# A change to a kernel

A Trainium2 kernel in Tile for eight cores. Each change is traced through the code before it is run; then its result is given, and at the end why.

## The inputs

From the reference program:

~~~python
kernel_name = 'mk_cond_seq_d1_seqx_r4_8a4a62'
~~~

The reference program's inputs, by name, type and shape, before any split over the cores:

~~~text
x: bfloat16 [16, 256, 256]
cond_1024: bfloat16 [16, 256]
L0_cond_adaln_mamba_w: bfloat16 [256, 768]
L0_cond_adaln_mamba_b: bfloat16 [768]
L0_cond_adaln_mlp_w: bfloat16 [256, 768]
L0_cond_adaln_mlp_b: bfloat16 [768]
L0_cond_mlp_w1: bfloat16 [256, 512]
L0_cond_mlp_w2: bfloat16 [256, 512]
L0_cond_mlp_w3: bfloat16 [512, 256]
L0_cond_fwd_in_w: bfloat16 [256, 1024]
L0_cond_fwd_xproj_w: bfloat16 [512, 640]
L0_cond_fwd_dt_bias: bfloat16 [512]
L0_cond_fwd_A_log: bfloat16 [512, 64]
L0_cond_fwd_D: bfloat16 [512]
L0_cond_fwd_out_w: bfloat16 [512, 256]
L0_cond_bwd_in_w: bfloat16 [256, 1024]
L0_cond_bwd_xproj_w: bfloat16 [512, 640]
L0_cond_bwd_dt_bias: bfloat16 [512]
L0_cond_bwd_A_log: bfloat16 [512, 64]
L0_cond_bwd_D: bfloat16 [512]
L0_cond_bwd_out_w: bfloat16 [512, 256]
~~~

## The kernel

This version passes the check below. Lines that stand in the diff are not repeated here, as marked.

~~~python
from concourse import mybir
BF = mybir.dt.bfloat16
F32 = mybir.dt.float32
ALU = mybir.AluOpType
ACTF = mybir.ActivationFunctionType
ENG = mybir.EngineType
EPS = 1e-5
PRE = "L0_cond_"
DIRS = ("fwd", "bwd")
T = 512
L = 256
TC = 8
def input_shard_spec():
    ax = ("core_a", "core_b", "hbm")
    return {"x": (ax, None, None), "cond_1024": (ax, None)}
def kernel(tc, ins, outs):
    nc = tc.nc
    W = {k[len(PRE):]: v[:] for k, v in ins.items() if k.startswith(PRE)}
    x, cond, out = ins["x"][:], ins["cond_1024"][:], outs[0][:]
    with tc.sbuf_pool(name="const", bufs=1) as cp:
        IJ = cp.tile([128, 3, 128], BF, name="IJ")
        M16 = cp.tile([128, 16], BF, name="M16")
        maskq = cp.tile([128, 4], F32, name="maskq")
        M64 = cp.tile([128, 64], BF, name="M64")
        ones = cp.tile([1, 128], BF, name="ones")
        nc.gpsimd.memset(IJ[:], 0.0)
        def diag(ap, n, base, step):
            nc.gpsimd.affine_select(out=ap, in_=ap, pattern=[[step, n]], compare_op=ALU.not_equal, fill=1.0, base=base, channel_multiplier=1)
        diag(IJ[:, 0, :], 128, 0, -1)
        diag(IJ[:, 1, 0:64], 64, -63, 1)
        diag(IJ[:, 1, 64:128], 64, -127, 1)
        diag(IJ[:, 2, 64:128], 64, 0, -1)
        diag(IJ[:, 2, 0:64], 64, -64, -1)
        m16f = cp.tile([128, 16], F32, name="m16f")
        nc.vector.tensor_reduce(out=m16f[:], in_=IJ[:, 0, :].rearrange("p (l j) -> p j l", j=16), axis=mybir.AxisListType.X, op=ALU.add)
        nc.vector.tensor_copy(out=M16[:], in_=m16f[:])
        nc.vector.tensor_tensor(out=M64[:], in0=IJ[:, 0, 0:64], in1=IJ[:, 0, 64:128], op=ALU.add)
        nc.vector.tensor_reduce(out=maskq[:], in_=M64[:].rearrange("p (q e) -> p q e", q=4), axis=mybir.AxisListType.X, op=ALU.add)
        nc.gpsimd.memset(ones[:], 1.0)
        mhalf = cp.tile([128, 4], F32, name="mhalf")
        nc.gpsimd.memset(mhalf[:], -0.5)
# ... lines 42 to 48 stand in the diff
            dtX[d] = cp.tile([128, 8, 64], BF, name=f"dtX_{d}")
            dtY[d] = cp.tile([128, 8, L], BF, name=f"dtY_{d}")
            Ut[d] = cp.tile([128, 4, 512], BF, name=f"Ut_{d}")
            Ax[d] = cp.tile([128, 4, 8, 64], BF, name=f"Ax_{d}")
# ... lines 53 to 61 stand in the diff
        CH = [TC] * 31 + [7]
        CT0 = [1 + sum(CH[:c]) for c in range(len(CH))]
        CHUNK = [0] + [c for c, n in enumerate(CH) for _ in range(n)]
        GN = [8 // n for n in CH]
        NB = [16 // g for g in GN]
        END = [sum(NB[:c + 1]) for c in range(len(CH))]
        ORDER = [(c, f, g0) for c in range(len(CH)) for f in range(2) for g0 in range(0, 8, GN[c])]
# ... lines 69 to 75 stand in the diff
            def make_B(d, tb, h, lo, hi, eng):
                if lo == 0:
                    Bx[d, tb, h] = ep.tile([128, 32, 64], BF, name=f"Bx_{d}", bufs=2)
# ... lines 79 to 91 stand in the diff
                    return
                c, f, g0 = ORDER[emitted]
                emitted += 1
                d, n = DIRS[f], CH[c]
                G = GN[c]
                if g0 == 0:
                    A[d, c] = ep.tile([128, TC, 512], BF, name=f"A_{d}", bufs=3)
                ag = get() if get else psA.tile([128, 512], F32, name="arg")
                for g in range(G):
                    for q in range(4):
                        for b in range(2):
                            R = slice((1 - b) * 64, (2 - b) * 64)
                            o = ag[b * 64:b * 64 + 64, g * 64 * n:(g + 1) * 64 * n].rearrange("p (t q e) -> p q t e", q=4, e=16)[:, q]
                            nc.tensor.matmul(o, lhsT=Ax[d][R, q, g0 + g, :], rhs=E[d, c][R, g0 + g, 0:n, :], start=True, stop=True)
                o = A[d, c][:, 0:n].rearrange("p t (g j e) -> p g j t e", g=4, j=2)[:, g0 % 4:g0 % 4 + G, g0 // 4]
                nc.scalar.activation(out=o, in_=ag[:, 0:G * n * 64].rearrange("p (g t e) -> p g t e", g=G, t=n), func=ACTF.Exp, scale=-1.0)
# ... lines 108 to 114 stand in the diff
                adr[s] = ep.tile([1, 256], BF, name=f"adr_{s}")
            for d in DIRS:
                inz[d] = ep.tile([128, 2, 512], BF, name=f"inz_{d}")
                xpw[d] = ep.tile([128, 4, 640], BF, name=f"xpw_{d}")
                hT[d] = ep.tile([128, 2, 4, 2, 64], BF, name=f"hT_{d}")
                cb[d] = ep.tile([128, 4], F32, name=f"cb_{d}")
# ... lines 121 to 127 stand in the diff
                    o = ps[:, 2 * c:2 * c + 2]
                    for k in range(2):
                        nc.tensor.matmul(o, lhsT=adw[s][:, k, c * 128:(c + 1) * 128], rhs=cT[:, k, :], start=(k == 0), stop=(k == 1))
                pv = ps[:, 0:8].rearrange("p (c b) -> p c b", c=4)
                nc.vector.tensor_tensor(out=m[:], in0=pv, in1=adT[s][:].unsqueeze(2).to_broadcast([128, 4, 2]), op=ALU.add)
                nc.vector.tensor_scalar(out=m[:, 2:4, :], in0=m[:, 2:4, :], scalar1=1.0, scalar2=None, op0=ALU.add)
            def gate(s, g):
                ps = psA.tile([128, 512], F32, name="arg")
                for k in range(2):
                    nc.tensor.matmul(ps[:, :256], lhsT=cB[:, k].rearrange("p b i -> p (b i)"), rhs=adw[s][:, k, 512:768], start=(k == 0), stop=False)
                nc.tensor.matmul(ps[:, :256], lhsT=ones[:], rhs=adr[s][:], start=False, stop=True)
                nc.scalar.activation(out=g[:], in_=ps[:, :256], func=ACTF.Copy)
            def zproj(ps, d, m):
                for k in range(2):
                    nc.tensor.matmul(ps[:], lhsT=inz[d][:, k, m * 128:(m + 1) * 128], rhs=hT[d][:, k].rearrange("p a b t -> p (a b t)"), start=(k == 0), stop=(k == 1))
                nc.vector.tensor_copy(out=sz[d][:, m, :], in_=ps[:])
            def c_state(ps, d, lo, hi):
                for tb in range(lo, hi):
                    for b in range(2):
                        nc.tensor.matmul(ps[b * 64:(b + 1) * 64, tb * 64:(tb + 1) * 64], lhsT=bc[d][:, tb, 64:128], rhs=IJ[:, 0, b * 64:(b + 1) * 64], start=True, stop=True)
                nc.vector.tensor_copy(out=CT[d][:, lo * 64:hi * 64], in_=ps[:, lo * 64:hi * 64])
            def u_tok(ps, d, tb):
                for m in range(4):
# ... lines 151 to 157 stand in the diff
                def load(eng, dst, src):
                    eng.dma_start(out=dst, in_=src)
                def kp(w):
                    return w.rearrange("(k p) n -> p k n", p=128)
                c2 = pp.tile([2, 256], BF, name="c2")
# ... lines 163 to 168 stand in the diff
                load(nc.scalar, c2[:], cond)
                load(nc.sync, adw["mamba"][:], kp(W["adaln_mamba_w"]))
                load(nc.scalar, adT["mamba"][:], W["adaln_mamba_b"][0:512].rearrange("(k p) -> p k", p=128))
                for d in DIRS:
                    load(nc.sync, alog[d][:], kp(W[f"{d}_A_log"]))
                for d in DIRS:
                    load(nc.sync, inx[d][:], kp(W[f"{d}_in_w"][:, 0:512]))
# ... lines 176 to 184 stand in the diff
                load(nc.sync, adT["mlp"][:], W["adaln_mlp_b"][0:512].rearrange("(k p) -> p k", p=128))
                for d in DIRS:
# ... lines 187 to 199 stand in the diff
                xn = pp.tile([128, 4, 256], BF, name="xn")
                ps = misc()
                for k in range(2):
                    nc.tensor.matmul(ps[:, 2 * k:2 * k + 2], lhsT=c2[:, k * 128:(k + 1) * 128], rhs=IJ[0:2, 2, 64:66], start=True, stop=True)
                for k in range(4):
                    nc.vector.bn_stats(out=st[:, k, :], in_=xt[:, k, :])
                    nc.vector.bn_aggr(out=mv[:, k, :], in_=st[:, k, :])
                nc.vector.tensor_scalar(out=rs[:], in0=mv[:, :, 1], scalar1=EPS, scalar2=None, op0=ALU.add)
                nc.gpsimd.tensor_tensor(out=rs[:], in0=rs[:], in1=mhalf[:], op=ALU.pow)
                nc.vector.tensor_copy(out=cT[:], in_=ps[:, 0:4].rearrange("p (k b) -> p k b", k=2))
                for d in DIRS:
                    dtbf[d] = pp.tile([128, 4], F32, name=f"dtbf_{d}")
                    nc.vector.tensor_copy(out=dtbf[d][:], in_=dtb[d][:])
                m1 = pp.tile([128, 4, 2], F32, name="m1")
                warm(10)
                modvec(misc(), "mamba", m1)
                for k in range(4):
                    nc.vector.tensor_scalar(out=xn[:, k, :], in0=xt[:, k, :], scalar1=mv[:, k, 0:1], scalar2=rs[:, k:k + 1], op0=ALU.subtract, op1=ALU.mult)
                Ae = {d: pp.tile([128, 4, 64], BF, name=f"Ae_{d}") for d in DIRS}
                for d in DIRS:
                    nc.scalar.activation(out=Ae[d][:], in_=alog[d][:], func=ACTF.Exp)
                nc.scalar.preload_act_table(ACTF.Silu)
                warm(4)
                for f, d in enumerate(DIRS):
                    for dm in range(2):
                        ps = misc()
                        for tb in range(4):
                            o = (tb, 3 - tb)[f]
                            nc.tensor.matmul(ps[:, o * 128:(o + 1) * 128], lhsT=xn[:, tb, dm * 128:(dm + 1) * 128], rhs=IJ[:, f, :], start=True, stop=True)
                        for bp in range(2):
                            o = hT[d][:, dm, :, bp, :]
                            i_ = ps[:].rearrange("p (k b i) -> p k b i", k=4, b=2)[:, :, bp, :]
                            if bp == 0:
                                nc.vector.tensor_scalar(out=o, in0=i_, scalar1=m1[:, 2 + dm, bp:bp + 1], scalar2=m1[:, dm, bp:bp + 1], op0=ALU.mult, op1=ALU.add)
# ... lines 234 to 265 stand in the diff
                    nc.vector.tensor_copy(out=bc[d][:, lo:hi].rearrange("p a b -> p (a b)"), in_=ps[:, lo * 128:hi * 128])
                def permute0(d):
                    ps = misc()
                    for g in range(8):
                        tok = dt[d][:, g % 4, 0:128].rearrange("p (b i) -> p b i", b=2)
                        for b in range(2):
                            nc.tensor.matmul(ps[(1 - b) * 64:(2 - b) * 64, g * 64:(g + 1) * 64], lhsT=IJ[:, 0, (g // 4) * 64:(g // 4 + 1) * 64], rhs=tok[:, b, :], start=True, stop=True)
# ... lines 273 to 327 stand in the diff
            ):
                def outer(d, t):
                    H[d, t] = ps1.tile([128, 512], F32, name=f"H_{d}")
                    tb, tt = divmod(t, 64)
                    h, i = divmod(tt, 32)
                    for b in range(2):
                        q = slice(b * 64, b * 64 + 64)
                        nc.tensor.matmul(H[d, t][b * 64:b * 64 + 64, :], lhsT=Bx[d, tb, h][q, i, :], rhs=Ut[d][q, tb, :], start=True, stop=(t == 0))
                def cterm(t, f):
# ... lines 337 to 352 stand in the diff
                pend = [(t, f) for t in range(1, L) for f in range(2)]
                hold = 0
                pe = act = 0.0
                def can_c(n):
                    return hold == 0 and pend and 2 * pend[0][0] + pend[0][1] <= n
                def next_c():
                    nonlocal hold, pe, act
# ... lines 360 to 368 stand in the diff
                    nonlocal pe, act
                    bank()
                    pe += 0.26
                    act += 0.478
                def unit(t, f, goal, own):
                    nonlocal hold, pe, act
                    n = 2 * t + f
                    pe = max(0.0, pe - 0.602)
# ... lines 377 to 383 stand in the diff
                    elif lag >= 6:
                        nC = 2
                    elif not can_c(n):
                        nA = 1 if act < 0.6 else 0
                    elif lag >= 2 and pe < 0.35:
# ... lines 389 to 394 stand in the diff
                    own()
                    for _ in range(nA):
                        if can_a(t):
                            next_a()
                    if emitted == len(ORDER) and ends and pe < 0.5:
                        fn, args = ends.pop(0)
                        fn(*args)
                        pe += 0.53
                def late_pool():
                    for d in DIRS:
                        put_C(d, 0, 1)
                        make_B(d, 0, 1, 0, 32, nc.gpsimd)
# ... lines 407 to 412 stand in the diff
                    modvec(psA.tile([128, 512], F32, name="arg"), "mlp", m2)
                ends = [(gate, ("mamba", g1)), (modvec2, ()), (gate, ("mlp", g2))]
                gated = False
# ... lines 416 to 422 stand in the diff
                                nc.sync.dma_start_transpose(out=Ut[e][:, 1:4, m * 128:(m + 1) * 128], in_=u[e][:, m, 128:512])
                    if t == 100:
                        late_misc()
                    while emitted < END[CHUNK[t]]:
                        bank()
                    for f, d in enumerate(DIRS):
                        tmp = TMP[d, t] = sp.tile([128, 512], BF, name=f"tmp_{d}", bufs=8)
                        c = CHUNK[t]
                        i = t - CT0[c]
                        nc.vector.tensor_tensor(out=tmp[:], in0=H[d, t - 1][:], in1=A[d, c][:, i, :], op=ALU.mult)
                        if t + 1 < L:
                            for b in range(2):
                                q = slice(b * 64, b * 64 + 64)
                                nc.tensor.matmul(H[d, t][q, :], lhsT=IJ[q, 0, b * 64:b * 64 + 64], rhs=tmp[q, :], start=False, stop=True)
                        goal = END[c] + (NB[c + 1] * (2 * i + f + 1) // (2 * CH[c]) if c + 1 < len(CH) else 0)
                        unit(t, f, goal, (lambda: outer(d, t + 1)) if t + 2 < L else lambda: None)
                        if emitted == len(ORDER) and not gated:
                            gated = True
                            for e in DIRS:
                                nc.scalar.activation(out=sz[e][:], in_=sz[e][:], func=ACTF.Silu)
                while pend:
                    next_c()
                for fn, args in ends:
                    fn(*args)
        with (
            tc.sbuf_pool(name="tail", bufs=1, reuse_waits="tile") as tp,
            tc.psum_pool(name="psT", bufs=8, reuse_waits="tile") as ps2,
        ):
            def tmisc():
                return ps2.tile([128, 512], F32, name="tmisc")
            w1 = tp.tile([128, 2, 512], BF, name="w1")
            w2 = tp.tile([128, 2, 512], BF, name="w2")
            w3 = tp.tile([128, 4, 256], BF, name="w3")
            nc.sync.dma_start(out=w1[:], in_=W["mlp_w1"].rearrange("(k p) n -> p k n", p=128))
            nc.sync.dma_start(out=w2[:], in_=W["mlp_w2"].rearrange("(k p) n -> p k n", p=128))
            nc.sync.dma_start(out=w3[:], in_=W["mlp_w3"].rearrange("(k p) n -> p k n", p=128))
            for d in DIRS:
                yg[d] = tp.tile([128, 4, T], BF, name=f"yg_{d}")
            ob = tp.tile([128, 4, 256], BF, name="ob")
            x1 = tp.tile([128, 4, 256], F32, name="x1")
            x1g = tp.tile([128, 4, 256], F32, name="x1g")
            xn2 = tp.tile([128, 4, 256], BF, name="xn2")
            h2 = tp.tile([128, 2, 4, 128], BF, name="h2")
            gT = tp.tile([128, 4, 4, 128], BF, name="gT")
            ft = tp.tile([128, 4, 256], F32, name="ft")
            KS = (1, 2, 0, 3)
            fins = [tp.tile([128, 256], BF, name=f"fin{n}") for n in range(4)]
            everys = [tp.tile([128, 8, 256], BF, name=f"every{n}") for n in range(4)]
            def mixer(k):
                for f, d in ((1, "bwd"), (0, "fwd")):
                    tb = (k, 3 - k)[f]
                    ps = tmisc()
                    for dg in range(4):
# ... lines 476 to 482 stand in the diff
                tb = 3 - k
                ps = tmisc()
                for dg in range(4):
                    nc.tensor.matmul(ps[:, :256], lhsT=yg["bwd"][:, dg, tb * 128:(tb + 1) * 128], rhs=ow["bwd"][:, dg, :], start=(dg == 0), stop=(dg == 3))
                nc.scalar.activation(out=ob[:, tb, :], in_=ps[:, :256], func=ACTF.Copy)
                ps = tmisc()
                for dg in range(4):
                    nc.tensor.matmul(ps[:, :256], lhsT=yg["fwd"][:, dg, k * 128:(k + 1) * 128], rhs=ow["fwd"][:, dg, :], start=(dg == 0), stop=False)
                nc.tensor.matmul(ps[:, :256], lhsT=IJ[:, 1, :], rhs=ob[:, tb, :], start=False, stop=True)
                nc.vector.tensor_tensor(out=x1g[:, k, :], in0=ps[:, :256], in1=g1[:], op=ALU.mult)
                nc.gpsimd.tensor_tensor(out=x1[:, k, :], in0=x1g[:, k, :], in1=xt[:, k, :], op=ALU.add)
            def norm(ks):
                st = tp.tile([128, 2, 6], F32, name="st2", bufs=2)
                mv = tp.tile([128, 2, 2], F32, name="mv2", bufs=2)
                rs = tp.tile([128, 2, 2], F32, name="rs2", bufs=2)
                for j, k in enumerate(ks):
                    nc.vector.bn_stats(out=st[:, j, :], in_=x1[:, k, :])
                    nc.vector.bn_aggr(out=mv[:, j, :], in_=st[:, j, :])
                nc.vector.tensor_scalar(out=rs[:, :, 0], in0=mv[:, :, 1], scalar1=EPS, scalar2=None, op0=ALU.add)
                nc.gpsimd.tensor_tensor(out=rs[:, :, 0], in0=rs[:, :, 0], in1=mhalf[:, 0:2], op=ALU.pow)
                nc.vector.scalar_tensor_tensor(out=rs[:, :, 1], in0=mv[:, :, 0], scalar=-1.0, in1=rs[:, :, 0], op0=ALU.mult, op1=ALU.mult)
                for j, k in enumerate(ks):
                    nc.scalar.activation(out=xn2[:, k, :], in_=x1[:, k, :], func=ACTF.Identity, scale=rs[:, j, 0:1], bias=rs[:, j, 1:2])
            def modulate(ks):
                for dm in range(2):
                    ps = tmisc()
                    for j, k in enumerate(ks):
                        nc.tensor.matmul(ps[:, j * 128:(j + 1) * 128], lhsT=xn2[:, k, dm * 128:(dm + 1) * 128], rhs=IJ[:, 0, :], start=True, stop=True)
                    n = KS.index(ks[0])
                    for bp in range(2):
                        s = slice(bp * 64, bp * 64 + 64)
                        o, i_ = h2[:, dm, n:n + 2, s], ps[:, 0:256].rearrange("p (k t) -> p k t", k=2)[:, :, s]
                        if bp == 0:
                            nc.vector.tensor_scalar(out=o, in0=i_, scalar1=m2[:, 2 + dm, 0:1], scalar2=m2[:, dm, 0:1], op0=ALU.mult, op1=ALU.add)
                        else:
                            nc.scalar.activation(out=o, in_=i_, func=ACTF.Identity, scale=m2[:, 2 + dm, 1:2], bias=m2[:, dm, 1:2])
            def mlp(n):
                for m in range(4):
                    ps = tmisc()
                    for w, o in ((w1, ps[:, 0:256]), (w2, ps[:, 256:512])):
                        for k in range(2):
                            nc.tensor.matmul(o, lhsT=w[:, k, m * 128:(m + 1) * 128], rhs=h2[:, k, n:n + 2].rearrange("p a b -> p (a b)"), start=(k == 0), stop=(k == 1))
                    sg1 = tp.tile([128, 256], BF, name="sg1", bufs=4)
                    nc.scalar.activation(out=sg1[:], in_=ps[:, 0:256], func=ACTF.Silu)
                    nc.vector.tensor_tensor(out=gT[:, m, n:n + 2].rearrange("p a b -> p (a b)"), in0=ps[:, 256:512], in1=sg1[:], op=ALU.mult)
            def final(n):
                ps = tmisc()
                for m in range(4):
                    nc.tensor.matmul(ps[:, :256], lhsT=gT[:, m, n, :], rhs=w3[:, m, :], start=(m == 0), stop=(m == 3))
                nc.vector.tensor_tensor(out=ft[:, n, :], in0=ps[:, :256], in1=g2[:], op=ALU.mult)
                eng = nc.vector if n == 3 else nc.gpsimd
                eng.tensor_tensor(out=fins[n][:], in0=ft[:, n, :], in1=x1[:, KS[n], :], op=ALU.add)
            mixer(1)
            mixer(2)
            outproj(1)
            outproj(2)
            mixer(0)
            norm((1, 2))
            mixer(3)
            modulate((1, 2))
            outproj(0)
            outproj(3)
            mlp(0)
            norm((0, 3))
            final(0)
            final(1)
            modulate((0, 3))
            mlp(2)
            final(2)
            final(3)
            orow = out.rearrange("(r two) (k p) d -> two k p r d", two=2, p=64)
            with tc.collective(replica_groups=[list(range(8))], shared_outs=[e[:] for e in everys], sems=4) as cc:
                sems = list(cc.sems)
                for n in range(4):
                    cc.remote_dma_broadcast_einops(everys[n][:], fins[n][:], remote_sem=sems[n], repeat="R p f -> S p R f")
                for n in range(4):
                    cc.wait_inc(sems[n], 16, acquire=[everys[n][:]])
            for n, k in enumerate(KS):
                for bp in range(2):
                    eng = (nc.sync, nc.scalar)[bp]
                    eng.dma_start(out=orow[bp, k], in_=everys[n][bp * 64:bp * 64 + 64, :, :])
~~~

## The check

Each version is built for the chip and then run in the instruction-level simulator with its race detector on. The run must end, and the outputs must be finite and agree with the reference within bounds. A version can fail by a data race, a semaphore race, a deadlock, NaN or inf, wrong values, a read of memory that it has not written, or a refusal by the build. The simulator fills memory that was never written with NaN and refuses most reads of bytes that still belong to an earlier tile. Tile gives a tile its slot at its first write; tiles of one tag take their slots in the order in which the code first writes them, while other ready work may be reordered; a deadlock over slots is found when the kernel is built.

## Change 1, to the kernel above

~~~diff
--- before.py
+++ after.py
@@ -42,7 +42,7 @@
         xt = cp.tile([128, 4, 256], BF, name="xt")
         ow, dD = {}, {}
         dtY = {}
-        xs, sz, dtX, Ut, Ax, dcb, yg, ysb, CT, bc = {}, {}, {}, {}, {}, {}, {}, {}, {}, {}
+        xs, sz, dtX, Ut, Ax, dcb, yg, CT, bc = {}, {}, {}, {}, {}, {}, {}, {}, {}
         for d in DIRS:
             xs[d] = cp.tile([128, 4, T], BF, name=f"xs_{d}")
             sz[d] = cp.tile([128, 4, T], BF, name=f"sz_{d}")
@@ -53,9 +53,10 @@
             dcb[d] = cp.tile([128, 4, 128], BF, name=f"dcb_{d}")
             CT[d] = cp.tile([128, L], BF, name=f"CT_{d}")
             bc[d] = cp.tile([128, 4, 128], BF, name=f"bc_{d}")
-            ysb[d] = cp.tile([128, 4, 512], BF, name=f"ysb_{d}")
             dD[d] = cp.tile([128, 4, 128], BF, name=f"dD_{d}")
             ow[d] = cp.tile([128, 4, 256], BF, name=f"ow_{d}")
+        ysb = cp.tile([128, 8, 512], BF, name="ysb")
+        Psel = cp.tile([128, 2, 2, 128], BF, name="Psel")
         g1 = cp.tile([128, 256], F32, name="g1")
         g2 = cp.tile([128, 256], F32, name="g2")
         m2 = cp.tile([128, 4, 2], F32, name="m2")
@@ -69,7 +70,7 @@
         Bx, E, A, Y, H, TMP, Cx = {}, {}, {}, {}, {}, {}, {}
         with (
             tc.sbuf_pool(name="early", bufs=1) as ep,
-            tc.psum_pool(name="psA", bufs=2) as psA,
+            tc.psum_pool(name="psA", bufs=3) as psA,
             tc.manual_schedule(engines={ENG.PE, ENG.DVE, ENG.Activation, ENG.Pool}),
         ):
             emitted = 0
@@ -79,13 +80,14 @@
                 n = hi - lo
                 eng.tensor_tensor(out=Bx[d, tb, h][:, lo:hi], in0=bc[d][:, tb, 0:64].unsqueeze(1).to_broadcast([128, n, 64]), in1=M64[:, 32 * h + lo:32 * h + hi].unsqueeze(2).to_broadcast([128, n, 64]), op=ALU.mult)
             def put_C(d, tb, h):
-                view = Cx[d, h][:].rearrange("p (t s) -> p t s", s=65)[:, :, 32 * h]
+                view = Cx[d, h][:].rearrange("p (t s) -> p t s", s=65)[:, :, 32 * DIRS.index(d)]
                 t0 = tb * 64 + h * 32
                 nc.gpsimd.tensor_copy(out=view, in_=CT[d][:, t0:t0 + 32])
-            def make_E(d, c, eng):
-                e = E[d, c] = ep.tile([128, 8, TC, 16], BF, name=f"E_{d}", bufs=2)
-                n, t0 = CH[c], CT0[c]
-                eng.tensor_tensor(out=e[:, :, 0:n], in0=(dtX if t0 + n <= 64 else dtY)[d][:, :, t0:t0 + n].unsqueeze(3).to_broadcast([128, 8, n, 16]), in1=M16[:].unsqueeze(1).unsqueeze(1).to_broadcast([128, 8, n, 16]), op=ALU.mult)
+            def make_E(d, c, eng, lo=0, hi=8):
+                if lo == 0:
+                    E[d, c] = ep.tile([128, 8, TC, 16], BF, name=f"E_{d}", bufs=2)
+                n, t0, w = CH[c], CT0[c], hi - lo
+                eng.tensor_tensor(out=E[d, c][:, lo:hi, 0:n], in0=(dtX if t0 + n <= 64 else dtY)[d][:, lo:hi, t0:t0 + n].unsqueeze(3).to_broadcast([128, w, n, 16]), in1=M16[:].unsqueeze(1).unsqueeze(1).to_broadcast([128, w, n, 16]), op=ALU.mult)
             def bank(get=None):
                 nonlocal emitted
                 if emitted >= len(ORDER):
@@ -108,7 +110,7 @@
                 if g0 + G == 8 and c + 2 < len(CH):
                     make_E(d, c + 2, nc.gpsimd)
             cb = {}
-            adw, inx, inz, xpw, alog, dtb, Dk, adT, adr, hT, dtbf = {}, {}, {}, {}, {}, {}, {}, {}, {}, {}, {}
+            adw, inx, inz, xpw, alog, dtb, Dk, adT, adr, hT, dtbf, dtb4 = {}, {}, {}, {}, {}, {}, {}, {}, {}, {}, {}, {}
             for s in ("mamba", "mlp"):
                 adw[s] = ep.tile([128, 2, 768], BF, name=f"adw_{s}")
                 adT[s] = ep.tile([128, 4], BF, name=f"adT_{s}")
@@ -121,7 +123,7 @@
                 Dk[d] = ep.tile([128, 4], BF, name=f"Dk_{d}")
             cT = ep.tile([128, 2, 2], BF, name="cT")
             cB = ep.tile([128, 2, 2, 64], BF, name="cB")
-            dt = ysb
+            dt = {"fwd": ysb[:, 4:8], "bwd": ep.tile([128, 4, T], BF, name="dt_bwd")[:]}
             u = {d: ep.tile([128, 4, T], BF, name=f"u_{d}") for d in DIRS}
             def modvec(ps, s, m):
                 for c in range(4):
@@ -151,7 +153,7 @@
                     nc.tensor.matmul(ps[:, m * 128:(m + 1) * 128], lhsT=u[d][:, m, tb * 128:(tb + 1) * 128], rhs=IJ[:, 0, :], start=True, stop=True)
             with (
                 tc.sbuf_pool(name="pre", bufs=1) as pp,
-                tc.psum_pool(name="psP", bufs=6) as ps0,
+                tc.psum_pool(name="psP", bufs=5) as ps0,
             ):
                 def misc():
                     return ps0.tile([128, 512], F32, name="misc")
@@ -163,6 +165,8 @@
                 for d in DIRS:
                     inx[d] = pp.tile([128, 2, 512], BF, name=f"inx_{d}")
                     alog[d] = pp.tile([128, 4, 64], BF, name=f"alog_{d}")
+                    dtb4[d] = pp.tile([128, 128], BF, name=f"dtb4_{d}")
+                    nc.gpsimd.memset(dtb4[d][:], 0.0)
                     dtb[d] = pp.tile([128, 4], BF, name=f"dtb_{d}")
                 load(nc.sync, xt[0:64], x[0].rearrange("(k p) d -> p k d", p=64))
                 load(nc.scalar, xt[64:128], x[1].rearrange("(k p) d -> p k d", p=64))
@@ -176,9 +180,11 @@
                 for d in DIRS:
                     load(nc.scalar, dtb[d][:], W[f"{d}_dt_bias"].rearrange("(k p) -> p k", p=128))
                 for d in DIRS:
+                    load(nc.scalar, dtb4[d][0:4], W[f"{d}_dt_bias"].rearrange("(k p) -> k p", p=128))
+                for d in DIRS:
+                    load(nc.sync, inz[d][:], kp(W[f"{d}_in_w"][:, 512:1024]))
+                for d in DIRS:
                     load(nc.sync, xpw[d][:], kp(W[f"{d}_xproj_w"]))
-                for d in DIRS:
-                    load(nc.sync, inz[d][:], kp(W[f"{d}_in_w"][:, 512:1024]))
                 load(nc.sync, adw["mlp"][:], kp(W["adaln_mlp_w"]))
                 for s in ("mamba", "mlp"):
                     load(nc.sync, adr[s][:], W[f"adaln_{s}_b"][512:768].unsqueeze(0))
@@ -187,13 +193,19 @@
                     load(nc.sync, Dk[d][:], W[f"{d}_D"].rearrange("(k p) -> p k", p=128))
                 for d in DIRS:
                     load(nc.sync, ow[d][:], kp(W[f"{d}_out_w"]))
-                wz = ysb["fwd"][:, 0, :]
+                wz = ysb[:, 0, :]
                 nc.vector.memset(wz, 0.0)
                 def warm(n, cols=512):
                     ps = misc()
                     for _ in range(n):
                         nc.tensor.matmul(ps[:, 0:cols], lhsT=wz[:, 0:128], rhs=wz[:, 0:cols], start=True, stop=True)
                 warm(8)
+                sel4 = pp.tile([128, 4, 128], BF, name="sel4")
+                nc.gpsimd.tensor_copy(out=sel4[:], in_=IJ[:, 0, 0:4].unsqueeze(2).to_broadcast([128, 4, 128]))
+                nc.gpsimd.memset(Psel[:], 0.0)
+                for f in range(2):
+                    for h in range(2):
+                        nc.gpsimd.tensor_copy(out=Psel[:, f, h].rearrange("p (b h i) -> p b h i", b=2, h=2)[:, :, h], in_=IJ[:, 2].rearrange("p (b h i) -> p b h i", b=2, h=2)[:, :, f])
                 st = pp.tile([128, 4, 6], F32, name="st")
                 mv = pp.tile([128, 4, 2], F32, name="mv")
                 rs = pp.tile([128, 4], F32, name="rs")
@@ -234,32 +246,36 @@
                             else:
                                 nc.scalar.activation(out=o, in_=i_, func=ACTF.Identity, scale=m1[:, 2 + dm, bp:bp + 1], bias=m1[:, dm, bp:bp + 1])
                 warm(3)
-                for d in DIRS:
-                    for m in range(4):
-                        ps = misc()
-                        for k in range(2):
-                            nc.tensor.matmul(ps[:], lhsT=inx[d][:, k, m * 128:(m + 1) * 128], rhs=hT[d][:, k].rearrange("p a b t -> p (a b t)"), start=(k == 0), stop=(k == 1))
-                        nc.scalar.activation(out=xs[d][:, m, :], in_=ps[:], func=ACTF.Silu)
+                def inproj(d, m):
+                    ps = misc()
+                    for k in range(2):
+                        nc.tensor.matmul(ps[:], lhsT=inx[d][:, k, m * 128:(m + 1) * 128], rhs=hT[d][:, k].rearrange("p a b t -> p (a b t)"), start=(k == 0), stop=(k == 1))
+                    nc.scalar.activation(out=xs[d][:, m, :], in_=ps[:], func=ACTF.Silu)
                 def spread_A(d):
                     ps = misc()
                     for jj in range(2):
                         for h in range(2):
                             nc.tensor.matmul(ps[h * 64:(h + 1) * 64, jj * 256:(jj + 1) * 256], lhsT=IJ[:, 0, jj * 64:(jj + 1) * 64], rhs=Ae[d][:].rearrange("p g s -> p (g s)"), start=True, stop=True)
+                    raw = pp.tile([128, 512], BF, name=f"raw_{d}")
+                    nc.vector.tensor_copy(out=raw[:], in_=ps[:])
                     for q in range(4):
-                        nc.vector.tensor_scalar(out=Ax[d][:, q].rearrange("p g s -> p (g s)"), in0=ps[:], scalar1=maskq[:, q:q + 1], scalar2=None, op0=ALU.mult)
-                for d in DIRS:
+                        nc.vector.tensor_scalar(out=Ax[d][:, q].rearrange("p g s -> p (g s)"), in0=raw[:], scalar1=maskq[:, q:q + 1], scalar2=None, op0=ALU.mult)
+                for d in DIRS:
+                    for m in range(4):
+                        inproj(d, m)
                     spread_A(d)
+                zs = [(zproj, (d, m)) for m in range(4) for d in DIRS]
+                for fn, args in zs[0:2]:
+                    fn(misc(), *args)
                 for d in DIRS:
                     for h in range(2):
                         Cx[d, h] = ep.tile([128, 32 * 65], BF, name=f"Cx_{d}{h}")
                         nc.gpsimd.memset(Cx[d, h][:], 0.0)
-                def xproj(d, o, m, lo, hi):
+                def xproj(d, o, m, lo, hi, first=True):
                     for k in range(4):
-                        nc.tensor.matmul(o, lhsT=xpw[d][:, k, m * 128:(m + 1) * 128], rhs=xs[d][:, k, lo:hi], start=(k == 0), stop=(k == 3))
-                def soft(d, m, lo, hi, i_):
-                    nc.scalar.activation(out=dt[d][:, m, lo:hi], in_=i_, func=ACTF.Softplus, bias=dtbf[d][:, m:m + 1])
-                def bc_tok(d, lo, hi):
-                    ps = misc()
+                        nc.tensor.matmul(o, lhsT=xpw[d][:, k, m * 128:(m + 1) * 128], rhs=xs[d][:, k, lo:hi], start=(first and k == 0), stop=(k == 3))
+                def bc_tok(d, lo, hi, ps=None):
+                    ps = ps or misc()
                     for tb in range(lo, hi):
                         for k in range(4):
                             nc.tensor.matmul(ps[:, tb * 128:(tb + 1) * 128], lhsT=xs[d][:, k, tb * 128:(tb + 1) * 128], rhs=xpw[d][:, k, 512:640], start=(k == 0), stop=(k == 3))
@@ -273,55 +289,51 @@
                     nc.vector.tensor_copy(out=dtX[d][:], in_=ps[:].rearrange("p (g t) -> p g t", g=8))
                 for d in DIRS:
                     ps = misc()
+                    nc.tensor.matmul(ps[:], lhsT=dtb4[d][:], rhs=sel4[:].rearrange("p a b -> p (a b)"), start=True, stop=False)
                     for m in range(4):
-                        xproj(d, ps[:, m * 128:(m + 1) * 128], m, 0, 128)
-                    for m in range(4):
-                        soft(d, m, 0, 128, ps[:, m * 128:(m + 1) * 128])
+                        xproj(d, ps[:, m * 128:(m + 1) * 128], m, 0, 128, first=False)
+                    nc.scalar.activation(out=dt[d][:, :, 0:128], in_=ps[:].rearrange("p (m t) -> p m t", m=4), func=ACTF.Softplus)
+                nc.scalar.preload_act_table(ACTF.Exp)
+                def xrest(ps, d, m, on_act):
+                    xproj(d, ps[:, 0:384], m, 128, 512)
+                    o = dt[d][:, m, 128:512]
+                    if on_act:
+                        nc.scalar.activation(out=o, in_=ps[:, 0:384], func=ACTF.Identity, bias=dtbf[d][:, m:m + 1])
+                    else:
+                        nc.vector.tensor_scalar(out=o, in0=ps[:, 0:384], scalar1=dtbf[d][:, m:m + 1], scalar2=None, op0=ALU.add)
+                for d in DIRS:
+                    bc_tok(d, 0, 1)
+                xrest(misc(), "fwd", 0, False)
+                permute0("fwd")
+                make_E("fwd", 0, nc.vector, 0, 2)
+                make_E("fwd", 0, nc.vector, 2, 8)
+                xrest(misc(), "fwd", 1, False)
+                permute0("bwd")
+                make_E("bwd", 0, nc.gpsimd)
+                for d in DIRS:
+                    make_E(d, 1, nc.gpsimd)
+                for d in DIRS:
+                    make_B(d, 0, 0, 0, 8, nc.gpsimd)
+                for d in DIRS:
                     nc.vector.tensor_tensor(out=u[d][:, :, 0:128], in0=dt[d][:, :, 0:128], in1=xs[d][:, :, 0:128], op=ALU.mult)
-                def xrest(d, m):
-                    ps = misc()
-                    xproj(d, ps[:, 0:384], m, 128, 512)
-                    soft(d, m, 128, 512, ps[:, 0:384])
-                for m in range(4):
-                    xrest("fwd", m)
-                for d in DIRS:
-                    permute0(d)
-                    make_E(d, 0, nc.vector)
-                    make_E(d, 1, nc.gpsimd)
-                xrest("bwd", 0)
-                for d in DIRS:
-                    ps = misc()
+                def bc_rest(ps, d):
+                    bc_tok(d, 1, 4, ps)
+                def u_first(ps, d):
                     u_tok(ps, d, 0)
                     nc.vector.tensor_copy(out=Ut[d][:, 0, :], in_=ps[:])
-                xrest("bwd", 1)
-                for d in DIRS:
-                    bc_tok(d, 0, 1)
-                    make_B(d, 0, 0, 0, 8, nc.vector)
-                xrest("bwd", 2)
-                xrest("bwd", 3)
-                def cb_tok(d):
-                    bc_tok(d, 1, 4)
-                for d in DIRS:
-                    for jj in range(2):
-                        for b in range(2):
-                            src = dt[d][jj * 64:jj * 64 + 64].rearrange("p g (k b i) -> p (g k) b i", b=2, i=64)[:, :, b, :]
-                            dst = dtY[d][(1 - b) * 64:(2 - b) * 64, jj * 4:jj * 4 + 4, :].rearrange("p g (k i) -> p (g k) i", i=64)
-                            nc.sync.dma_start(out=dst, in_=src)
-                side = [(cb_tok, (d,)) for d in DIRS] + [(c_state, (d, 0, 4)) for d in DIRS] + [(zproj, (d, m)) for m in range(4) for d in DIRS]
-                for n in range(END[0]):
+                def first_pool(ps):
+                    for d in DIRS:
+                        put_C(d, 0, 0)
+                        make_B(d, 0, 0, 8, 32, nc.gpsimd)
+                side = [(xrest, ("fwd", 2, True)), (xrest, ("fwd", 3, False)), (u_first, ("fwd",)), (u_first, ("bwd",)), (xrest, ("bwd", 0, True)), (bc_rest, ("fwd",)), (xrest, ("bwd", 1, False)), (bc_rest, ("bwd",)), (c_state, ("fwd", 0, 4)), (c_state, ("bwd", 0, 4)), (first_pool, ()), (xrest, ("bwd", 2, True)), (xrest, ("bwd", 3, False))] + zs[2:]
+                for n in range(12):
                     bank(misc)
-                    for _ in range(3 if n == 1 else 1 if n > 1 else 0):
+                    for _ in range(2 if n % 2 else 1):
                         if side:
                             fn, args = side.pop(0)
-                            fn(*((() if fn is cb_tok else (misc(),)) + args))
-                    if n == 3:
-                        for d in DIRS:
-                            put_C(d, 0, 0)
-                            make_B(d, 0, 0, 8, 32, nc.gpsimd)
-                for d in DIRS:
-                    prod = pp.tile([128, 4, 64], F32, name=f"prod_{d}")
-                    nc.vector.tensor_tensor(out=prod[:], in0=bc[d][:, :, 0:64], in1=bc[d][:, :, 64:128], op=ALU.mult)
-                    nc.vector.tensor_reduce(out=cb[d][:], in_=prod[:], axis=mybir.AxisListType.X, op=ALU.add)
+                            fn(*((None,) if fn is first_pool else (misc(),)), *args)
+                for fn, args in side:
+                    fn(misc(), *args)
             with (
                 tc.sbuf_pool(name="scan", bufs=1, reuse_waits="tile") as sp,
                 tc.psum_pool(name="psS", bufs=2, reuse_waits="tile") as ps1,
@@ -337,16 +349,18 @@
                     d = DIRS[f]
                     tb, tt = divmod(t, 64)
                     h, i = divmod(tt, 32)
-                    if (d, tb) not in Y:
-                        Y[d, tb] = ps1.tile([128, 512], F32, name=f"Y_{d}", bufs=1)
+                    j = t // 32
+                    if j not in Y:
+                        Y[j] = ps1.tile([128, 512], F32, name="Y", bufs=1)
                     for b in range(2):
                         q = slice(b * 64, b * 64 + 64)
-                        nc.tensor.matmul(Y[d, tb][(1 - b) * 64:(2 - b) * 64, :], lhsT=Cx[d, h][q, i * 64:(i + 1) * 64], rhs=TMP[d, t][q, :], start=(t == 1 or tt == 0), stop=(tt == 63))
-                    if tt == 63:
-                        nc.scalar.activation(out=ysb[d][:, tb, :], in_=Y[d, tb][:], func=ACTF.Copy)
-                    if tt % 32 == 31 and tb + 1 < 4:
-                        make_B(d, tb + 1, h, 0, 32, nc.gpsimd)
-                        put_C(d, tb + 1, h)
+                        nc.tensor.matmul(Y[j][(1 - b) * 64:(2 - b) * 64, :], lhsT=Cx[d, h][q, i * 64:(i + 1) * 64], rhs=TMP[d, t][q, :], start=(f == 0 and (t == 1 or i == 0)), stop=(f == 1 and i == 31))
+                    if i == 31:
+                        if f == 1:
+                            nc.scalar.activation(out=ysb[:, j, :], in_=Y[j][:], func=ACTF.Copy)
+                        if tb + 1 < 4:
+                            make_B(d, tb + 1, h, 0, 32, nc.gpsimd)
+                            put_C(d, tb + 1, h)
                 for t in (1, 0):
                     for d in DIRS:
                         outer(d, t)
@@ -360,9 +374,9 @@
                     ct, f = pend.pop(0)
                     cterm(ct, f)
                     pe += 0.24
-                    if ct % 64 == 63:
+                    if ct % 32 == 31 and f == 1:
                         act += 0.478
-                        hold = 3 * f
+                        hold = 3
                 def can_a(t):
                     return emitted < len(ORDER) and ORDER[emitted][0] <= CHUNK[t - 1] + 2
                 def next_a():
@@ -377,7 +391,7 @@
                     act = max(0.0, act - 0.602)
                     hold = max(0, hold - 1)
                     lag = n - 2 * pend[0][0] - pend[0][1] if pend else 0
-                    late = goal + 2 - emitted
+                    late = goal + 12 - emitted
                     nC, nA = 1, 1
                     if emitted == len(ORDER):
                         nC = 1 + (lag >= 1 and pe < 0.35)
@@ -389,6 +403,8 @@
                         nC, nA = 2, int(late > 0)
                     elif late > 0 and act < 0.2 and pe < 0.35:
                         nA = 2
+                    if act > 0.6:
+                        nA = 0
                     for _ in range(nC):
                         if can_c(n):
                             next_c()
@@ -407,6 +423,13 @@
                 def late_misc():
                     nc.gpsimd.tensor_copy(out=cB[:], in_=cT[:].unsqueeze(3).to_broadcast([128, 2, 2, 64]))
                     for d in DIRS:
+                        prod = sp.tile([128, 4, 64], F32, name=f"prod_{d}")
+                        nc.gpsimd.tensor_tensor(out=prod[:], in0=bc[d][:, :, 0:64], in1=bc[d][:, :, 64:128], op=ALU.mult)
+                        w = 32
+                        while w:
+                            o = prod[:, :, 0:w] if w > 1 else cb[d][:].unsqueeze(2)
+                            nc.gpsimd.tensor_tensor(out=o, in0=prod[:, :, 0:w], in1=prod[:, :, w:2 * w], op=ALU.add)
+                            w //= 2
                         nc.gpsimd.tensor_tensor(out=dcb[d][:], in0=IJ[:, 0:1, :].to_broadcast([128, 4, 128]), in1=cb[d][:].unsqueeze(2).to_broadcast([128, 4, 128]), op=ALU.mult)
                         nc.gpsimd.tensor_tensor(out=dD[d][:], in0=IJ[:, 0:1, :].to_broadcast([128, 4, 128]), in1=Dk[d][:].unsqueeze(2).to_broadcast([128, 4, 128]), op=ALU.mult)
                 def modvec2():
@@ -416,7 +439,18 @@
                 for t in range(1, L):
                     if t == 10:
                         late_pool()
-                    if t == 16:
+                    if t == 20:
+                        for e in DIRS:
+                            nc.scalar.activation(out=dt[e][:, :, 128:512], in_=dt[e][:, :, 128:512], func=ACTF.Softplus)
+                        nc.scalar.preload_act_table(ACTF.Exp)
+                        act += 5.2
+                        for e in DIRS:
+                            for jj in range(2):
+                                for b in range(2):
+                                    src = dt[e][jj * 64:jj * 64 + 64].rearrange("p g (k b i) -> p (g k) b i", b=2, i=64)[:, :, b, :]
+                                    dst = dtY[e][(1 - b) * 64:(2 - b) * 64, jj * 4:jj * 4 + 4, :].rearrange("p g (k i) -> p (g k) i", i=64)
+                                    nc.sync.dma_start(out=dst, in_=src)
+                    if t == 26:
                         for e in DIRS:
                             nc.gpsimd.tensor_tensor(out=u[e][:, :, 128:512], in0=dt[e][:, :, 128:512], in1=xs[e][:, :, 128:512], op=ALU.mult)
                             for m in range(4):
@@ -476,7 +510,8 @@
                         o = ps[:, dg * 128:(dg + 1) * 128]
                         nc.tensor.matmul(o, lhsT=dD[d][:, dg, :], rhs=xs[d][:, dg, tb * 128:(tb + 1) * 128], start=True, stop=False)
                         nc.tensor.matmul(o, lhsT=Ut[d][:, tb, dg * 128:(dg + 1) * 128], rhs=dcb[d][:, tb, :], start=False, stop=False)
-                        nc.tensor.matmul(o, lhsT=ysb[d][:, tb, dg * 128:(dg + 1) * 128], rhs=IJ[:, 2, :], start=False, stop=True)
+                        for h in range(2):
+                            nc.tensor.matmul(o, lhsT=ysb[:, 2 * tb + h, dg * 128:(dg + 1) * 128], rhs=Psel[:, f, h, :], start=False, stop=(h == 1))
                     s = slice(tb * 128, (tb + 1) * 128)
                     nc.vector.tensor_tensor(out=yg[d][:, :, s], in0=ps[:].rearrange("p (g t) -> p g t", g=4), in1=sz[d][:, :, s], op=ALU.mult)
             def outproj(k):
~~~

### Trace

1. Hunks in order.
 - `ysb` becomes one const tile [128,8,512]; `Psel` is added.
 - psA goes from 2 to 3 bufs.
 - `put_C` takes column offset 32·f; `make_E` can be split.
 - `dt` is a view of `ysb[:, 4:8]` for fwd and a new early tile `dt_bwd` for bwd.
 - psP goes from 6 to 5 bufs.
 - `dtb4`, `sel4` and `raw_{d}` are added; the loads are reordered.
 - The dt bias for the first 128 columns goes through a matmul; the rest is stored raw, with Softplus at t == 20.
 - The side list is rebuilt and 12 banks are emitted early.
 - One `Y` tag of 1 buf serves both directions.
 - `prod_{d}` moves from pool pre to pool scan and is summed on Pool.
 - `mixer` reads two `ysb` blocks through `Psel`.

2. PSUM banks. In pre: psA 3 + psP 5 = 8. In scan: H_fwd 2 + H_bwd 2 + Y 1 + psA 3 = 8. The Trainium skill gives 8 banks, so both fit exactly.

3. Shared Y. Does one bank hold both directions?
 - `put_C` writes column t·65 + 32f = 64t + (t + 32f), so block i feeds output row i + 32f; the last is 31·65 + 32 = 2047 < 2080.
 - Starts come at f = 0 for t = 1, 32, 64, …, one per 64-partition half. Pend order is (t,0),(t,1), so f = 1 always accumulates.
 - The copy comes at i = 31, f = 1. j runs 0 to 7, the last at t = 255.
 - `Y[j+1]` is first written after that copy has been queued on ScalarE, so there is no cycle.

4. Psel. Column (b,h,i) of `Psel[:, f, h]` copies `IJ[:, 2]` column (b,f,i), whose 1 stands in row (1-b, f, i). `ysb[:, 2*tb+h]` holds direction f, output half 1-b, in rows (1-b)·64 + 32f + i. These agree. Columns of the other h stay zero from the memset, so the two matmuls add disjoint halves.

5. Bias matmul. `sel4[p,a,:]` is 1 for p = a, and `dtb4` has bias rows 0 to 3 over zeros, so column block a gets bias[a·128 + m]. That matmul starts the whole bank and the xproj matmuls use `first=False`; the written bits are set, so on the chip they add. On the chip the value is right.

6. Is all of raw dt written before t = 20?
 - fwd m = 0, 1 are direct; fwd 2, 3 and bwd 0 to 3 are in `side`.
 - `side` has 13 + 6 = 19 entries; 12 trips pop 6·1 + 6·2 = 18, and the last zproj runs in the closing loop. `first_pool` is the 11th pop, at n = 7, after both c_state.
 - The in-place Softplus then covers columns 128 to 511. The bf16 rounding before Softplus costs some accuracy, but nothing printed makes it large.

7. dtY before its readers. The first chunk with t0 + n > 64 is c = 7 (57 + 8). `make_E(d, 7)` is issued by the last bank of c = 5, which `can_a` allows only from CHUNK[t-1] ≥ 3, so t ≥ 26. The DMAs are issued at t = 20, ahead of it.

8. Early banks. END[0] is 16, and 12 are emitted with misc; at t = 1 `while emitted < END[CHUNK[t]]` emits the other four. `E["fwd",2]` waits only for matmuls issued before it on PE. The `late` offset of 12 is still capped by `can_a`, hence three A slots.

9. Overlap of `dt["fwd"]` and `ysb`. The copy of j = 4 is at t ≥ 159, while the reads of dt are issued at t = 20 and 26; Tile tracks the tile's accesses and orders them.

10. Pool sum. w = 32,16,…,2 adds in place, then w = 1 writes `cb[d][:].unsqueeze(2)` as [128,4,1] in F32. `dcb` follows. Legal and complete.

11. SBUF. Does the growth still fit? Bytes per partition, small tiles rounded to 32:
 - Const, small and shared: IJ 768, M16/maskq/M64/ones/m16f/mhalf 544, xt 2048.
 - Const, large: xs 8192, sz 8192, dtX 2048, dtY 8192, Ut 8192, Ax 8192.
 - Const, rest: dcb 2048, CT 1024, bc 2048, ysb 8192, Psel 1024, dD 2048, ow 4096, g1 and g2 2048, m2 32. Sum 68928.
 - Early: adw 6144, adT 64, adr 1024, inz 4096, xpw 10240, hT 4096, cb/Dk/cT 160, cB 512, dt_bwd 4096, u 8192, Cx 4·4160 = 16640, Bx 16384, E 8192, A 2·3·8192 = 49152. Sum 128992.
 - Together 197920.

12. Pool pre holds about 12.5 KB: inx 4096, raw 2048, xn 2048, alog 1024, Ae 1024, sel4 1024, dtb4 512, c2 512 and smalls. The total is near 210.5 KB, under about 212,800.

13. Pool scan lies inside early: tmp is 2·8·1024 = 16384, prod is 2·1024 = 2048. The total is 197920 + 18432 = 216352. The Trainium skill gives 224 KiB active less 16 KiB of descriptor scratch, about 208 KiB = 212992. The sum is 3360 over. Without Psel, dt_bwd and the scan prod (7168) it was 209184, which fits, in keeping with the kernel having passed. Can other tiles give room? pre has closed by then and is not counted; early stays open through the scan, since `A`, `Bx` and `Cx` are used in it. Nothing printed shrinks.

14. Weighing. On the chip, dataflow, banks and order close. The space sum over const, early and scan exceeds the stated usable size by 3360 bytes, certain on any schedule if the scratch is reserved and early's tiles keep their bytes. The remaining doubt is whether this build reserves the full 16 KiB. The forecast is a refusal for lack of SBUF when pool scan is placed.

Verdict before the run: the build refuses it (chance of passing: 36 in 100).

### Result

The version was refused by the build.

~~~text
ValueError: Not enough space for pool "scan" with 18 kb per partition, max_allocated=0 in MemoryType.SB. There was 14.5625 kb per partition left
Pool allocated at kernel.py:383
~~~

## Why change 1 failed

Another version passed the same check. Against the failing version:

~~~diff
--- before.py
+++ after.py
@@ -50,11 +50,13 @@
             dtY[d] = cp.tile([128, 8, L], BF, name=f"dtY_{d}")
             Ut[d] = cp.tile([128, 4, 512], BF, name=f"Ut_{d}")
             Ax[d] = cp.tile([128, 4, 8, 64], BF, name=f"Ax_{d}")
-            dcb[d] = cp.tile([128, 4, 128], BF, name=f"dcb_{d}")
             CT[d] = cp.tile([128, L], BF, name=f"CT_{d}")
             bc[d] = cp.tile([128, 4, 128], BF, name=f"bc_{d}")
-            dD[d] = cp.tile([128, 4, 128], BF, name=f"dD_{d}")
             ow[d] = cp.tile([128, 4, 256], BF, name=f"ow_{d}")
+        diags = cp.tile([128, 4, 512], BF, name="diags")
+        for f, d in enumerate(DIRS):
+            dcb[d] = diags[:, f].rearrange("p (k t) -> p k t", k=4)
+            dD[d] = diags[:, 2 + f].rearrange("p (k t) -> p k t", k=4)
         ysb = cp.tile([128, 8, 512], BF, name="ysb")
         Psel = cp.tile([128, 2, 2, 128], BF, name="Psel")
         g1 = cp.tile([128, 256], F32, name="g1")
@@ -123,7 +125,7 @@
                 Dk[d] = ep.tile([128, 4], BF, name=f"Dk_{d}")
             cT = ep.tile([128, 2, 2], BF, name="cT")
             cB = ep.tile([128, 2, 2, 64], BF, name="cB")
-            dt = {"fwd": ysb[:, 4:8], "bwd": ep.tile([128, 4, T], BF, name="dt_bwd")[:]}
+            dt = {"fwd": ysb[:, 4:8], "bwd": diags[:]}
             u = {d: ep.tile([128, 4, T], BF, name=f"u_{d}") for d in DIRS}
             def modvec(ps, s, m):
                 for c in range(4):
@@ -273,7 +275,7 @@
                         nc.gpsimd.memset(Cx[d, h][:], 0.0)
                 def xproj(d, o, m, lo, hi, first=True):
                     for k in range(4):
-                        nc.tensor.matmul(o, lhsT=xpw[d][:, k, m * 128:(m + 1) * 128], rhs=xs[d][:, k, lo:hi], start=(first and k == 0), stop=(k == 3))
+                        nc.tensor.matmul(o, lhsT=xpw[d][:, k, m * 128:(m + 1) * 128], rhs=xs[d][:, k, lo:hi], start=(first and k == 0), stop=(k == 3 and (first or m == 3)))
                 def bc_tok(d, lo, hi, ps=None):
                     ps = ps or misc()
                     for tb in range(lo, hi):
~~~

Pool `scan` does not fit while `const` and `early` are still open. The message gives the rule: 18 kb per partition are asked for and 14.5625 kb are left, so 3.4375 kb (3520 bytes) are missing.

The request is `tmp_{d}` with `bufs=8`, 2·8·1024 = 16384 bytes, plus the moved `prod_{d}`, 2·4·64·4 = 2048 bytes, together 18432. `pre` has closed by then, but `early` has not.

The change adds `Psel` (1024) to `const`, `dt_bwd` (4096) to `early`, and `prod_{d}` (2048) to `scan`, 7168 in all. Before it, the bwd `dt` lived in `ysb["bwd"]`. The merged `ysb` keeps its 8192 bytes, but only `ysb[:, 4:8]` serves as `dt`, for fwd. `prod_{d}` used to lie in `pre`.

The repair puts `dcb` and `dD` into one 4096-byte `diags` and sets `"bwd": diags[:]`, removing `dt_bwd`. That frees 4096 bytes, 576 more than needed, and is a real cure; the repair's other edit, to `stop` in `xproj`, allocates nothing. The bwd `dt` is last read by the DMAs issued at `t == 20` and the product at `t == 26`, before `late_misc()` writes `dcb` and `dD` at `t == 100`.

On a chip. The build refuses this version, so no program exists and nothing reaches a chip.

The trace in hindsight. The forecast was right. Step 13 decided it: its 18432 bytes for `scan` equal the reported 18 kb, and the pool it named is the pool refused. False: steps 13 and 14, "3360 over" and "by 3360 bytes"; the message gives 18 − 14.5625 kb = 3520 bytes. The printed tiles do recount to 197920, so against 212992 the message implies 198080; the 160 bytes between are not explained by any printed line. The doubt in step 14 about the reserved scratch is settled to within those 160 bytes: about 208 KiB were usable. The dataflow and PSUM findings of steps 3 to 10 are not run for this version.

To carry over. When a change moves a temporary out of a pool that closes early, or gives a borrowed buffer its own tile, add up in bytes every pool still open when the next pool is placed, with `bufs` multiplied in.
